# A change to a kernel

A Trainium2 kernel in Tile for eight cores. Each change is traced through the code before it is run; then its result is given, and at the end why.

## The inputs

From the reference program:

~~~python
kernel_name = 'mk_hybrid_d1_jaxref_r8_16f0fa'
~~~

The reference program's inputs, by name, type and shape, before any split over the cores:

~~~text
L0_attn_a_x: bfloat16 [8, 512, 128]
L0_attn_a_in_proj_w: bfloat16 [512, 128]
L0_attn_a_sel_proj_w: bfloat16 [2072, 128]
L0_attn_a_out_proj_w: bfloat16 [128, 512]
L0_attn_a_A_log: bfloat16 [8]
L0_attn_a_dt_bias: bfloat16 [8]
L0_attn_a_rms_weight: bfloat16 [512]
L0_attn_b_in_proj_w: bfloat16 [384, 128]
L0_attn_b_in_proj_b: bfloat16 [384]
L0_attn_b_out_proj_w: bfloat16 [128, 128]
L0_attn_b_out_proj_b: bfloat16 [128]
L0_ffn_weight: bfloat16 [128, 128]
L0_ffn_alpha: bfloat16 [1]
L0_ffn_bias: bfloat16 [128]
~~~

## The kernel

This version passes the check below.

~~~python
import math
import concourse.tile as tile
from concourse import mybir
F32 = mybir.dt.float32
BF16 = mybir.dt.bfloat16
AF = mybir.ActivationFunctionType
OP = mybir.AluOpType
AX = mybir.AxisListType
MM = OP.mult
NPE = 2
LAG = 3
def input_shard_spec() -> dict[str, tuple]:
    return {"L0_attn_a_x": (("core_a", "core_b", "hbm"), None, None)}
def kernel(tc: tile.TileContext, ins: dict, outs: list) -> None:
    nc = tc.nc
    V, S, G, T, Y = nc.vector, nc.scalar, nc.gpsimd, nc.tensor, nc.sync
    out = outs[0]
    x = ins["L0_attn_a_x"]
    win = ins["L0_attn_a_in_proj_w"]
    wsel = ins["L0_attn_a_sel_proj_w"]
    wout = ins["L0_attn_a_out_proj_w"]
    with (
        tc.sbuf_pool(name="sb", bufs=1) as sb,
        tc.sbuf_pool(name="wk", bufs=3) as wk,
        tc.psum_pool(name="pA", bufs=2) as pA,
        tc.psum_pool(name="pB", bufs=2) as pB,
        tc.psum_pool(name="pC", bufs=2) as pC,
        tc.psum_pool(name="pD", bufs=2) as pD,
    ):
        def ps(pool, shape, dtype=F32, name="p"):
            return pool.tile(shape, dtype, name=name, tag="p")
        S.preload_act_table_set("natural_log_exp_and_others")
        xa = sb.tile([128, 4, 128], BF16, name="xa")
        Y.dma_start(out=xa[:], in_=x[0].rearrange("(c p) d -> p c d", p=128))
        ws_n = sb.tile([24, 128], BF16, name="ws_n")
        Y.dma_start(out=ws_n[:], in_=wsel[2048:2072, :])
        dtb = sb.tile([128, 8], BF16, name="dtb")
        G.dma_start(out=dtb[:], in_=ins["L0_attn_a_dt_bias"][:].partition_broadcast(128))
        alog = sb.tile([128, 8], BF16, name="alog")
        G.dma_start(out=alog[:], in_=ins["L0_attn_a_A_log"][:].partition_broadcast(128))
        wu_n = sb.tile([128, 4, 128], BF16, name="wu_n")
        Y.dma_start(out=wu_n[:], in_=win.rearrange("(p b) d -> p b d", b=4))
        wc = sb.tile([128, 4, 2, 128], BF16, name="wc")
        wb = sb.tile([128, 4, 3, 128], BF16, name="wb")
        for hh in range(2):
            pr = slice(hh * 64, hh * 64 + 64)
            Y.dma_start(out=wc[pr], in_=wsel[1024:2048, :].rearrange("(g k i j) d -> k i g j d", k=2, i=64, j=2)[hh])
            Y.dma_start(out=wb[pr, :, 0:2], in_=wsel[0:1024, :].rearrange("(g k i j) d -> k i g j d", k=2, i=64, j=2)[hh])
        wo_n = sb.tile([128, 4, 128], BF16, name="wo_n")
        Y.dma_start(out=wo_n[:], in_=wout.rearrange("o (b p) -> o b p", p=128))
        xr = sb.tile([128, 4, 128], BF16, name="xr")
        Y.dma_start(out=xr[:], in_=x[0].rearrange("(p c) d -> p c d", c=4))
        vecs = sb.tile([8, 128], BF16, name="vecs")
        Y.dma_start(out=vecs[0:4], in_=ins["L0_attn_a_rms_weight"].rearrange("(a b) -> a b", b=128))
        Y.dma_start(out=vecs[4:7], in_=ins["L0_attn_b_in_proj_b"].rearrange("(a b) -> a b", b=128))
        Y.dma_start(out=vecs[7:8], in_=ins["L0_attn_b_out_proj_b"].rearrange("(a b) -> a b", b=128))
        wf_n = sb.tile([128, 128], BF16, name="wf_n")
        Y.dma_start(out=wf_n[:], in_=ins["L0_ffn_weight"][:, :])
        alpha = sb.tile([128, 1], BF16, name="alpha")
        Y.dma_start(out=alpha[:], in_=ins["L0_ffn_alpha"][:].partition_broadcast(128))
        fbias = sb.tile([128, 128], BF16, name="fbias")
        Y.dma_start(out=fbias[:], in_=ins["L0_ffn_bias"][:].partition_broadcast(128))
        bo_b = sb.tile([128, 128], BF16, name="bo_b")
        Y.dma_start(out=bo_b[:], in_=ins["L0_attn_b_out_proj_b"][:].partition_broadcast(128))
        wqkv_n = sb.tile([128, 3, 128], BF16, name="wqkv_n")
        Y.dma_start(out=wqkv_n[:], in_=ins["L0_attn_b_in_proj_w"].rearrange("(p b) d -> p b d", b=3))
        wbo_n = sb.tile([128, 128], BF16, name="wbo_n")
        Y.dma_start(out=wbo_n[:], in_=ins["L0_attn_b_out_proj_w"][:, :])
        onesb = sb.tile([128, 128], BF16, name="onesb")
        V.memset(onesb[:], 1.0)
        eps5 = sb.tile([128, 1], F32, name="eps5")
        V.memset(eps5[:], 1e-5)
        eps6 = sb.tile([128, 1], F32, name="eps6")
        V.memset(eps6[:], 1e-6)
        toff = sb.tile([128, 2, 32], F32, name="toff")
        V.memset(toff[:, 0], 0.0)
        V.memset(toff[:, 1], 0.25)
        TTa = sb.tile([128, 4, 128], BF16, name="TTa")
        V.memset(TTa[:], 0.0)
        TTb = sb.tile([128, 4, 128], BF16, name="TTb")
        V.memset(TTb[:], 0.0)
        idb = sb.tile([128, 128], BF16, name="idb")
        G.affine_select(out=idb[:], in_=onesb[:], pattern=[[-1, 128]], compare_op=OP.is_equal,
                        fill=0.0, base=0, channel_multiplier=1)
        tri = sb.tile([128, 128], BF16, name="tri")
        G.affine_select(out=tri[:], in_=onesb[:], pattern=[[1, 128]], compare_op=OP.is_ge,
                        fill=0.0, base=0, channel_multiplier=-1)
        sh1 = sb.tile([128, 128], BF16, name="sh1")
        G.affine_select(out=sh1[:], in_=onesb[:], pattern=[[-1, 128]], compare_op=OP.is_equal,
                        fill=0.0, base=-1, channel_multiplier=1)
        sh2 = sb.tile([128, 128], BF16, name="sh2")
        G.affine_select(out=sh2[:], in_=onesb[:], pattern=[[-1, 128]], compare_op=OP.is_equal,
                        fill=0.0, base=127, channel_multiplier=128)
        um = sb.tile([128, 128], BF16, name="um")
        zerob = sb.tile([128, 128], BF16, name="zerob")
        V.memset(zerob[:], 0.0)
        G.affine_select(out=um[:], in_=zerob[:], pattern=[[1, 128]], compare_op=OP.is_ge,
                        fill=-30000.0, base=0, channel_multiplier=-1)
        blk0 = sb.tile([128, 16], BF16, name="blk0")
        G.affine_select(out=blk0[:], in_=onesb[:, 0:16], pattern=[[-8, 16]], compare_op=OP.is_ge,
                        fill=0.0, base=0, channel_multiplier=1)
        blk = sb.tile([128, 16], BF16, name="blk")
        G.affine_select(out=blk[:], in_=blk0[:], pattern=[[8, 16]], compare_op=OP.is_ge,
                        fill=0.0, base=7, channel_multiplier=-1)
        oht = sb.tile([128, 8], BF16, name="oht")
        V.tensor_tensor(out=oht[:], in0=idb[:, 0:8], in1=idb[:, 8:16], op=OP.add)
        ohd = sb.tile([128, 8], BF16, name="ohd")
        V.tensor_copy(ohd[:, 0:2], oht[:, 0:2])
        V.tensor_tensor(out=ohd[:, 2:8], in0=oht[:, 2:8], in1=oht[:, 0:6], op=OP.subtract)
        pEs = [ps(pA, [128, 4, 128], name=f"pE{k}") for k in range(2)]
        for k in range(2):
            T.matmul(pEs[k][:], idb[:], um[:].unsqueeze(1).to_broadcast([128, 4, 128]), start=True, stop=False,
                     skip_group_check=True)
        def layernorm(src, dst):
            st = wk.tile([128, 4, 6], F32, name="bnst")
            mv = wk.tile([128, 4, 2], F32, name="bnmv")
            for c in range(4):
                V.bn_stats(out=st[:, c], in_=src[:, c])
                V.bn_aggr(out=mv[:, c], in_=st[:, c])
            lnv = wk.tile([128, 4], F32, name="lnv")
            S.activation(lnv[:], mv[:, :, 1], AF.Ln, bias=eps5[:])
            rs = wk.tile([128, 4], F32, name="rs")
            S.activation(rs[:], lnv[:], AF.Exp, scale=-0.5)
            for c in range(4):
                V.tensor_scalar(out=dst[:, c], in0=src[:, c], scalar1=mv[:, c, 0:1],
                                scalar2=rs[:, c:c + 1], op0=OP.subtract, op1=MM)
        def transpose4(src, pool):
            p = ps(pool, [128, 4, 128], BF16)
            for c in range(4):
                T.transpose(p[:, c], src[:, c], idb[:])
            return p
        def sm(name, shape=(128, 4, 8), dt=F32):
            return sb.tile(list(shape), dt, name=name)
        bc8 = lambda t: t[:].unsqueeze(1).to_broadcast([128, 4, 8])
        z1 = sb.tile([128, 4, 128], BF16, name="z1")
        layernorm(xa, z1)
        aneg = sm("aneg", (128, 8))
        S.activation(aneg[:], alog[:], AF.Exp)
        wsT = sb.tile([128, 24], BF16, name="wsT")
        p = ps(pD, [128, 24], BF16)
        T.transpose(p[:], ws_n[:], idb[0:24, 0:24])
        S.copy(wsT[:], p[:])
        zT = sb.tile([128, 4, 128], BF16, name="zT")
        p = ps(pD, [128, 4, 128], BF16)
        for c in range(4):
            ztr = T.transpose(p[:, c], z1[:, c], idb[:])
        V.tensor_copy(zT[:], p[:])
        psc = ps(pD, [128, 4, 24])
        for c in range(4):
            T.matmul(psc[:, c], zT[:, c], wsT[:], start=True, stop=True)
        ex = sm("ex", (128, 2, 4, 8))
        a0 = sm("a0")
        V.tensor_tensor(out=a0[:], in0=psc[:, :, 0:8], in1=bc8(dtb), op=OP.add)
        V.scalar_tensor_tensor(out=ex[:, 0], in0=a0[:], scalar=-1.0, in1=a0[:], op0=MM, op1=OP.min)
        V.tensor_scalar(out=ex[:, 1], in0=psc[:, :, 8:16], scalar1=-1.0, scalar2=80.0, op0=MM, op1=OP.min)
        ee = sm("ee", (128, 2, 4, 8))
        S.activation(ee[:], ex[:], AF.Exp)
        l1 = sm("l1")
        S.activation(l1[:], ee[:, 0], AF.Ln, bias=1.0)
        vv = sm("vv", (128, 3, 4, 8))
        V.scalar_tensor_tensor(out=vv[:, 0], in0=a0[:], scalar=0.0, in1=l1[:], op0=OP.max, op1=OP.add)
        V.tensor_tensor(out=vv[:, 1], in0=vv[:, 0], in1=psc[:, :, 16:24], op=MM)
        vh = sm("vh", (128, 2, 3, 4, 8), BF16)
        V.tensor_copy(vh[:, 0, 0:2], vv[:, 0:2])
        V.tensor_tensor(out=vh[:, 1, 0:2], in0=vv[:, 0:2], in1=vh[:, 0, 0:2], op=OP.subtract)
        pcum = ps(pC, [128, 2, 4, 8])
        for k in range(2):
            T.matmul(pcum[:], tri[:], vh[:, k, 0:2], start=(k == 0), stop=False, skip_group_check=True)
        for j in range(1, 4):
            for k in range(2):
                T.matmul(pcum[:, 1, j:4], onesb[:], vh[:, k, 1, 0:4 - j], start=False,
                         stop=(j == 3 and k == 1), skip_group_check=True)
        MAGIC = 12582912.0
        ya = sm("ya", (128, 2, 32))
        V.scalar_tensor_tensor(out=ya[:], in0=pcum[:, 1].rearrange("p c h -> p (c h)").unsqueeze(1).to_broadcast([128, 2, 32]),
                               scalar=1.0 / (2.0 * math.pi), in1=toff[:], op0=MM, op1=OP.add)
        kk = sm("kk", (128, 2, 32))
        V.tensor_scalar(out=kk[:], in0=ya[:], scalar1=MAGIC, scalar2=MAGIC, op0=OP.add, op1=OP.subtract)
        V.tensor_tensor(out=ya[:], in0=ya[:], in1=kk[:], op=OP.subtract)
        S.activation(TTa[:, :, 0:16].rearrange("p c (k h) -> p k c h", k=2),
                     ya[:].rearrange("p k (c h) -> p k c h", c=4), AF.Sin, scale=6.283185)
        reload = S.preload_act_table_set("natural_log_exp_and_others")
        tc.keep_in_program_order(reload)
        rest = tc.issue_after(reload.ins)
        rest.__enter__()
        p = transpose4(TTa, pD)
        TRa = sb.tile([128, 4, 128], BF16, name="TRa")
        V.tensor_copy(TRa[:], p[:])
        tdr = nc.dram_tensor("trig_rows", [16, 512], BF16)
        Y.dma_start(out=tdr[:, :], in_=TRa[0:16].rearrange("p c t -> p (c t)"))
        trig = sb.tile([128, 8, 2, 512], BF16, name="trig")
        for h in range(NPE, 8):
            Y.dma_start(out=trig[:, h], in_=tdr[:, :].rearrange("(k h) t -> h k t", k=2)[h].partition_broadcast(128))
        lam = sm("lam")
        V.tensor_scalar(out=lam[:], in0=ee[:, 1], scalar1=1.0, scalar2=None, op0=OP.add)
        V.reciprocal(out=lam[:], in_=lam[:])
        gam = sm("gam")
        V.tensor_tensor(out=gam[:], in0=lam[:], in1=vv[:, 0], op=MM)
        V.tensor_tensor(out=vv[:, 2], in0=vv[:, 0], in1=gam[:], op=OP.subtract)
        V.tensor_copy(vh[:, 0, 2], vv[:, 2])
        V.tensor_tensor(out=vh[:, 1, 2], in0=vv[:, 2], in1=vh[:, 0, 2], op=OP.subtract)
        ptot = ps(pC, [128, 2, 4, 8])
        for k in range(2):
            T.matmul(ptot[:, 0], onesb[:], vh[:, k, 0], start=(k == 0), stop=False, skip_group_check=True)
        for k in range(2):
            T.matmul(ptot[:, 1], sh1[:], vh[:, k, 2], start=False, stop=False, skip_group_check=True)
            T.matmul(ptot[:, 1, 0:3], sh2[:], vh[:, k, 2, 1:4], start=False, stop=(k == 1), skip_group_check=True)
        cumA = sm("cumA")
        V.scalar_tensor_tensor(out=cumA[:], in0=pcum[:, 0], scalar=-1.0, in1=bc8(aneg), op0=MM, op1=MM)
        V.tensor_copy(TTb[:, :, 0:8], cumA[:])
        V.tensor_tensor(out=TTb[:, :, 8:16], in0=cumA[:], in1=TTb[:, :, 0:8], op=OP.subtract)
        p = transpose4(TTb, pD)
        TRb = sb.tile([128, 4, 128], BF16, name="TRb")
        V.tensor_copy(TRb[:], p[:])
        ww = sm("ww")
        V.tensor_tensor(out=ww[:], in0=gam[:], in1=ptot[:, 1], op=OP.add)
        nd = sm("nd")
        V.tensor_scalar(out=ww[:], in0=ww[:], scalar1=1e-18, scalar2=None, op0=OP.max)
        lw = sm("lw")
        S.activation(lw[:], ww[:], AF.Ln)
        V.tensor_tensor(out=nd[:], in0=gam[:], in1=ww[:], op=OP.subtract)
        bs = sm("bs")
        V.tensor_tensor(out=bs[:], in0=lw[:], in1=cumA[:], op=OP.subtract)
        dec = sm("dec", (128, 3, 4, 8))
        V.scalar_tensor_tensor(out=dec[:, 2], in0=ptot[:, 0], scalar=-1.0, in1=bc8(aneg), op0=MM, op1=MM)
        V.tensor_tensor(out=dec[:, 0], in0=dec[:, 2], in1=bs[:], op=OP.add)
        V.tensor_copy(dec[:, 1], cumA[:])
        edec = sm("edec", (128, 3, 4, 8))
        S.activation(edec[:], dec[:], AF.Exp)
        wq = sm("wq", (128, 2, 4, 8), BF16)
        V.tensor_tensor(out=wq[:], in0=TTa[:, :, 0:16].rearrange("p c (k h) -> p k c h", k=2),
                        in1=edec[:, 0].unsqueeze(1).to_broadcast([128, 2, 4, 8]), op=MM)
        etot = sm("etot", dt=BF16)
        V.tensor_copy(etot[:], edec[:, 2])
        V.tensor_scalar(out=wb[:, :, 2], in0=wb[:, :, 0], scalar1=-1.0, scalar2=None, op0=MM)
        AT = sb.tile([128, 8, 3, 128], BF16, name="AT")
        with tc.issue_after(ztr.ins):
            for h in range(8):
                g, k = h // 2, (h % 2) * 64
                p = ps(pB, [128, 2, 128])
                T.matmul(p[:], wc[k:k + 64, g, 0], wb[k:k + 64, g, 0:2], start=True, stop=False)
                T.matmul(p[:], wc[k:k + 64, g, 1], wb[k:k + 64, g, 1:3], start=False, stop=True)
                S.copy(AT[:, h, 0:2], p[:])
                V.tensor_scalar(out=AT[:, h, 2], in0=p[:, 1], scalar1=-1.0, scalar2=None, op0=MM)
        wuT = sb.tile([128, 4, 128], BF16, name="wuT")
        p = transpose4(wu_n, pD)
        V.tensor_copy(wuT[:], p[:])
        u = sb.tile([128, 4, 512], BF16, name="u")
        def uproj(c):
            p = ps(pC, [128, 512])
            T.matmul(p[:], zT[:, c], wuT[:].rearrange("d b p -> d p b"), start=True, stop=True)
            S.copy(u[:, c], p[:])
        uq = sb.tile([128, 2, 3, 512], BF16, name="uq")
        Q = sb.tile([128, 3, 2, 512], BF16, name="Q")
        h8 = lambda ap: ap.rearrange("p (h q) -> p h q", h=8)
        def qstate(c):
            for k in range(2):
                V.tensor_tensor(out=h8(uq[:, k, c]), in0=h8(u[:, c]),
                                in1=wq[:, k, c].unsqueeze(2).to_broadcast([128, 8, 64]), op=MM)
                p = ps(pC, [128, 512])
                T.matmul(p[:], z1[:, c], uq[:, k, c], start=True, stop=(c == 0))
                if c:
                    tmp = wk.tile([128, 512], BF16, name="qtmp")
                    V.tensor_tensor(out=h8(tmp[:]), in0=h8(Q[:, c - 1, k]),
                                    in1=etot[:, c].unsqueeze(2).to_broadcast([128, 8, 64]), op=MM)
                    T.matmul(p[:], idb[:], tmp[:], start=False, stop=True)
                S.copy(Q[:, c, k], p[:])
        yd = sb.tile([128, 4, 8, 64], BF16, name="yd")
        yo = sb.tile([128, 3, 8, 64], BF16, name="yo")
        yT = sb.tile([128, 4, 512], BF16, name="yT")
        yq = sb.tile([128, 4, 512], BF16, name="yq")
        PRs = {}
        def decay(h):
            pe = pEs[h % 2]
            T.matmul(pe[:], ohd[:, h:h + 1].to_broadcast([128, 128]), TRb[:], start=False, stop=True,
                     skip_group_check=True)
            E = wk.tile([128, 4, 128], BF16, name="E")
            for c in range(4):
                S.activation(E[:, c], pe[:, c], AF.Exp, bias=bs[:, c, h:h + 1])
            DG = wk.tile([128, 4, 128], BF16, name="DG")
            G.tensor_tensor(out=DG[:], in0=idb[:].unsqueeze(1).to_broadcast([128, 4, 128]),
                            in1=nd[:, :, h:h + 1].to_broadcast([128, 4, 128]), op=MM)
            G.tensor_tensor(out=E[:], in0=E[:], in1=DG[:], op=OP.add)
            return E
        def rotate(h):
            zz = wk.tile([128, 2, 4, 128], BF16, name="zz")
            for k in range(2):
                if h < NPE:
                    p = ps(pC, [128, 4, 128])
                    T.matmul(p[:], idb[:, k * 8 + h:k * 8 + h + 1].to_broadcast([128, 128]), TRa[:],
                             start=True, stop=True)
                    V.tensor_tensor(out=zz[:, k], in0=zT[:], in1=p[:], op=MM)
                else:
                    V.tensor_tensor(out=zz[:, k], in0=zT[:], in1=trig[:, h, k].rearrange("p (c t) -> p c t", c=4), op=MM)
            PR = sb.tile([128, 2, 4, 128], BF16, name=f"PR{h}")
            p = ps(pB, [128, 4, 128])
            T.matmul(p[:], AT[:, h, 0], zz[:, 0], start=True, stop=False)
            T.matmul(p[:], AT[:, h, 2], zz[:, 1], start=False, stop=True)
            S.copy(PR[:, 0], p[:])
            p = ps(pB, [128, 4, 128])
            T.matmul(p[:], AT[:, h, 0], zz[:, 1], start=True, stop=False)
            T.matmul(p[:], AT[:, h, 1], zz[:, 0], start=False, stop=True)
            S.copy(PR[:, 1], p[:])
            PRs[h] = PR
            return zz, PR
        def inner(h, zz, PR, E):
            pg = ps(pC, [128, 4, 128])
            for c in range(4):
                T.matmul(pg[:, c], zz[:, 0, c], PR[:, 0, c], start=True, stop=False)
                T.matmul(pg[:, c], zz[:, 1, c], PR[:, 1, c], start=False, stop=True)
            M = wk.tile([128, 4, 128], BF16, name="M")
            V.tensor_tensor(out=M[:], in0=pg[:], in1=E[:], op=MM)
            py = ps(pD, [128, 4, 64])
            for c in range(4):
                T.matmul(py[:, c], M[:, c], u[:, c, h * 64:h * 64 + 64], start=True, stop=True)
            S.copy(yd[:, :, h], py[:])
        def off(h):
            PR = PRs[h]
            py = ps(pD, [128, 3, 64])
            hs = slice(h * 64, h * 64 + 64)
            for c in range(3):
                T.matmul(py[:, c], PR[:, 0, c + 1], Q[:, c, 0, hs], start=True, stop=False)
                T.matmul(py[:, c], PR[:, 1, c + 1], Q[:, c, 1, hs], start=False, stop=True)
            V.tensor_tensor(out=yo[:, :, h], in0=py[:],
                            in1=edec[:, 1, 1:4, h:h + 1].to_broadcast([128, 3, 64]), op=MM)
        def ytrans(b):
            p = ps(pD, [128, 4, 128])
            for c in range(4):
                T.matmul(p[:, c], yd[:, c, 2 * b:2 * b + 2].rearrange("p h q -> p (h q)"), idb[:],
                         start=True, stop=(c == 0), skip_group_check=True)
                if c:
                    T.matmul(p[:, c], yo[:, c - 1, 2 * b:2 * b + 2].rearrange("p h q -> p (h q)"), idb[:],
                             start=False, stop=True, skip_group_check=True)
            V.tensor_copy(yT[:, b].rearrange("p (c t) -> p c t", c=4), p[:])
            if b == 3:
                S.activation(yq[:, b].rearrange("p (c t) -> p c t", c=4), p[:], AF.Square)
            else:
                G.tensor_tensor(out=yq[:, b], in0=yT[:, b], in1=yT[:, b], op=MM)
        for h in range(8 + LAG):
            if h < 8:
                E = decay(h)
                zz, PR = rotate(h)
                if h == 0:
                    for c in range(4):
                        uproj(c)
                inner(h, zz, PR, E)
            if 0 < h < 4:
                qstate(h - 1)
            if h >= LAG:
                off(h - LAG)
                if (h - LAG) % 2 == 1:
                    ytrans((h - LAG) // 2)
        p = ps(pD, [128, 8], BF16)
        T.transpose(p[:], vecs[:], idb[0:8, 0:8])
        vecT = sb.tile([128, 8], F32, name="vecT")
        V.tensor_copy(vecT[:], p[:])
        p = transpose4(wo_n, pD)
        woT = sb.tile([128, 4, 128], BF16, name="woT")
        for b in range(4):
            V.tensor_scalar(out=woT[:, b], in0=p[:, b], scalar1=vecT[:, b:b + 1], scalar2=None, op0=MM)
        aw = sb.tile([128, 128], F32, name="aw")
        asum = sb.tile([128, 1], F32, name="asum")
        S.activation(aw[:], wf_n[:], AF.Abs, accum_out=asum[:])
        onesf = sb.tile([128, 128], F32, name="onesf")
        G.memset(onesf[:], 1.0)
        p = ps(pD, [128, 1])
        T.matmul(p[:], onesf[:], asum[:], start=True, stop=True)
        thr = sb.tile([128, 2], F32, name="thr")
        V.tensor_scalar(out=thr[:, 0:1], in0=p[:], scalar1=1.0 / 16384.0, scalar2=0.7, op0=MM, op1=MM)
        V.tensor_scalar(out=thr[:, 1:2], in0=thr[:, 0:1], scalar1=-1.0, scalar2=None, op0=MM)
        tn = sb.tile([128, 2, 128], BF16, name="tn")
        V.tensor_scalar(out=tn[:, 0], in0=wf_n[:], scalar1=thr[:, 0:1], scalar2=None, op0=OP.is_gt)
        V.tensor_scalar(out=tn[:, 1], in0=wf_n[:], scalar1=thr[:, 1:2], scalar2=None, op0=OP.is_lt)
        tern = sb.tile([128, 128], BF16, name="tern")
        V.tensor_tensor(out=tern[:], in0=tn[:, 0], in1=tn[:, 1], op=OP.subtract)
        V.tensor_scalar(out=tern[:], in0=tern[:], scalar1=alpha[:], scalar2=None, op0=MM)
        p = ps(pD, [128, 128], BF16)
        T.transpose(p[:], tern[:], idb[:])
        wtT = sb.tile([128, 128], BF16, name="wtT")
        V.tensor_copy(wtT[:], p[:])
        p = ps(pD, [128, 3, 128], BF16)
        for b in range(3):
            T.transpose(p[:, b], wqkv_n[:, b], idb[:])
        wqkvT = sb.tile([128, 128, 3], BF16, name="wqkvT")
        V.tensor_copy(wqkvT[:].rearrange("d p b -> d b p"), p[:])
        wqkvF = wqkvT[:].rearrange("d p b -> d (p b)")
        wvT = sb.tile([128, 8, 16], BF16, name="wvT")
        G.tensor_copy(wvT[:], wqkvF[:, 256:384].rearrange("p (h d) -> p d h", d=8))
        wbo_p = sb.tile([128, 8, 16], BF16, name="wbo_p")
        G.tensor_copy(wbo_p[:], wbo_n[:].rearrange("p (h d) -> p d h", d=8))
        p = ps(pD, [128, 2, 128], BF16)
        T.transpose(p[:, 0], wbo_n[:], idb[:])
        T.transpose(p[:, 1], wbo_p[:].rearrange("p d h -> p (d h)"), idb[:])
        wboT = sb.tile([128, 2, 128], BF16, name="wboT")
        V.tensor_copy(wboT[:], p[:])
        bvb = sb.tile([128, 128], BF16, name="bvb")
        V.tensor_copy(bvb[:], vecT[:, 6:7].to_broadcast([128, 128]))
        p = ps(pD, [128, 128])
        T.matmul(p[:], bvb[:], wboT[:, 0], start=True, stop=True)
        bof = sb.tile([128, 128], F32, name="bof")
        V.tensor_tensor(out=bof[:], in0=p[:], in1=bo_b[:], op=OP.add)
        fb4 = lambda: fbias[:].unsqueeze(1).to_broadcast([128, 4, 128])
        pss = ps(pC, [128, 4])
        pa = ps(pB, [128, 4, 128])
        for b in range(4):
            for c in range(4):
                lw_ = yT[:, b].rearrange("p (t c) -> p c t", c=4)[:, c]
                lq_ = yq[:, b].rearrange("p (t c) -> p c t", c=4)[:, c]
                T.matmul(pa[:, c], lw_, woT[:, b], start=(b == 0 and c == 0), stop=(b == 3 and c == 3), skip_group_check=True)
                T.matmul(pss[:, c:c + 1], lq_, onesb[:, 0:1], start=(b == 0 and c == 0), stop=(b == 3 and c == 3), skip_group_check=True)
        l2 = sb.tile([128, 4], F32, name="l2")
        S.activation(l2[:], pss[:], AF.Ln, bias=eps6[:], scale=1.0 / 512.0)
        r2 = sb.tile([128, 4], F32, name="r2")
        S.activation(r2[:], l2[:], AF.Exp, scale=-0.5)
        x1 = sb.tile([128, 4, 128], F32, name="x1")
        for c in range(4):
            V.scalar_tensor_tensor(out=x1[:, c], in0=pa[:, c], scalar=r2[:, c:c + 1], in1=xr[:, c],
                                   op0=MM, op1=OP.add)
        def ffn(src, dst):
            sbias = wk.tile([128, 4, 128], F32, name="sbias")
            G.tensor_tensor(out=sbias[:], in0=src[:], in1=fb4(), op=OP.add)
            z = wk.tile([128, 4, 128], BF16, name="zf")
            layernorm(src, z)
            p = transpose4(z, pD)
            zt = wk.tile([128, 4, 128], BF16, name="ztf")
            V.tensor_copy(zt[:], p[:])
            p = ps(pA, [128, 4, 128])
            for c in range(4):
                T.matmul(p[:, c], zt[:, c], wtT[:], start=True, stop=True)
            V.tensor_tensor(out=dst[:], in0=p[:], in1=sbias[:], op=OP.add)
        x2 = sb.tile([128, 4, 128], BF16, name="x2")
        ffn(x1, x2)
        x2r = sb.tile([128, 512], BF16, name="x2r")
        grp = [list(range(8))]
        with tc.collective(replica_groups=grp, shared_outs=[x2r[:]], sems=1) as cc:
            (recv,) = cc.sems
            inc = cc.remote_dma_broadcast_einops(
                x2r[:], x2[:].rearrange("p c d -> p (c d)"), remote_sem=recv,
                rearrange="R (S i) f -> S (R i) f")
            cc.wait_inc(recv, inc, acquire=[x2r[:]])
        x2v = x2r[:].rearrange("p (c d) -> p c d", c=4)
        z3 = sb.tile([128, 4, 128], BF16, name="z3")
        layernorm(x2v, z3)
        x2b = sb.tile([128, 4, 128], F32, name="x2b")
        G.tensor_tensor(out=x2b[:], in0=x2v, in1=bof[:].unsqueeze(1).to_broadcast([128, 4, 128]), op=OP.add)
        p = transpose4(z3, pD)
        z3D = sb.tile([128, 8, 2, 64], BF16, name="z3D")
        V.tensor_copy(z3D[:, :, 0].rearrange("p s (c i) -> p c s i", c=4), p[:].rearrange("p c (s i) -> p c s i", s=8))
        S.copy(z3D[:, :, 1].rearrange("p s (c i) -> p c s i", c=4), p[:].rearrange("p c (s i) -> p c s i", s=8))
        qT = sb.tile([128, 4, 128], BF16, name="qT")
        kT = sb.tile([128, 8, 64], BF16, name="kT")
        p = ps(pA, [128, 512])
        T.matmul(p[:], wqkvF[:, 0:128], z3D[:, :, 0], start=True, stop=True)
        S.activation(qT[:].rearrange("p a b -> p (a b)"), p[:], AF.Identity, bias=vecT[:, 4:5])
        p = ps(pA, [128, 512])
        T.matmul(p[:], wqkvF[:, 128:256], z3D[:, :, 0], start=True, stop=True)
        V.tensor_scalar(out=kT[:].rearrange("p a b -> p (a b)"), in0=p[:], scalar1=vecT[:, 5:6], scalar2=None, op0=OP.add)
        v = sb.tile([128, 8, 128], BF16, name="v")
        for half in range(2):
            p = ps(pB, [128, 4, 128])
            for q in range(4):
                s = half * 4 + q
                T.matmul(p[:, q], z3D[:, s].rearrange("p a b -> p (a b)"),
                         wvT[:], start=True, stop=True)
            S.copy(v[:, half * 4:half * 4 + 4], p[:])
        psS = ps(pC, [128, 4, 8, 16])
        for j in range(4):
            pr = wk.tile([128, 8, 2, 64], BF16, name="pr", bufs=4)
            V.tensor_tensor(out=pr[:], in0=qT[:, j].rearrange("p (a b) -> p a b", a=2).unsqueeze(1).to_broadcast([128, 8, 2, 64]),
                            in1=kT[:].unsqueeze(2).to_broadcast([128, 8, 2, 64]), op=MM)
            for s in range(8):
                T.matmul(psS[:, j, s], pr[:, s].rearrange("p a b -> p (a b)"), blk[:], start=True, stop=True)
        mx = sb.tile([128, 4, 16], F32, name="mx")
        V.tensor_reduce(out=mx[:], in_=psS[:].rearrange("p j s h -> p j h s"), axis=AX.X, op=OP.max)
        sd = sb.tile([128, 4, 8, 16], F32, name="sd")
        V.tensor_tensor(out=sd[:], in0=psS[:], in1=mx[:].unsqueeze(2).to_broadcast([128, 4, 8, 16]), op=OP.subtract)
        es = sb.tile([128, 4, 8, 16], BF16, name="es")
        S.activation(es[:], sd[:], AF.Exp, scale=1.0 / math.sqrt(8.0))
        psum = ps(pB, [128, 4, 16])
        for s in range(8):
            T.matmul(psum[:], idb[:], es[:, :, s], start=(s == 0), stop=(s == 7))
        rsum = sb.tile([128, 4, 16], F32, name="rsum")
        V.reciprocal(out=rsum[:], in_=psum[:])
        rsb = sb.tile([128, 4, 16], BF16, name="rsb")
        V.tensor_copy(rsb[:], rsum[:])
        pb = sb.tile([128, 4, 8, 16], BF16, name="pb")
        V.tensor_tensor(out=pb[:], in0=es[:], in1=rsb[:].unsqueeze(2).to_broadcast([128, 4, 8, 16]), op=MM)
        pT = ps(pD, [128, 4, 128])
        for j in range(4):
            pv = wk.tile([128, 8, 8, 16], BF16, name="pv", bufs=4)
            V.tensor_tensor(out=pv[:], in0=v[:].rearrange("p s (d h) -> p s d h", d=8),
                            in1=pb[:, j].unsqueeze(2).to_broadcast([128, 8, 8, 16]), op=MM)
            for s in range(8):
                T.matmul(pT[:, j], pv[:, s].rearrange("p d h -> p (d h)"), idb[:], start=(s == 0), stop=(s == 7))
        aT = sb.tile([128, 4, 8, 16], BF16, name="aT")
        S.copy(aT[:].rearrange("p c s i -> p s c i"), pT[:].rearrange("p j (s c i) -> p (j s) c i", s=2, c=4))
        p = ps(pA, [128, 4, 128])
        for c in range(4):
            T.matmul(p[:, c], aT[:, c].rearrange("p s i -> p (s i)"), wboT[:, 1], start=True, stop=True)
        x3 = sb.tile([128, 4, 128], F32, name="x3")
        V.tensor_tensor(out=x3[:], in0=p[:], in1=x2b[:], op=OP.add)
        x4 = sb.tile([128, 4, 128], BF16, name="x4")
        ffn(x3, x4)
        every = sb.tile([128, 8, 512], BF16, name="every")
        with tc.collective(replica_groups=grp, shared_outs=[every[:]], sems=1) as cc:
            (recv,) = cc.sems
            inc = cc.remote_dma_broadcast_einops(
                every[:], x4[:].rearrange("p c d -> p (c d)"), remote_sem=recv, repeat="R p f -> S p R f")
            cc.wait_inc(recv, inc, acquire=[every[:]])
        for s in range(8):
            eng = (Y, S)[s % 2]
            eng.dma_start(out=out[s].rearrange("(r i c) d -> i r (c d)", r=8, i=16),
                          in_=every[s * 16:(s + 1) * 16])
        rest.__exit__(None, None, None)
~~~

## The check

Each version is built for the chip and then run in the instruction-level simulator with its race detector on. The run must end, and the outputs must be finite and agree with the reference within bounds. A version can fail by a data race, a semaphore race, a deadlock, NaN or inf, wrong values, a read of memory that it has not written, or a refusal by the build. The simulator fills memory that was never written with NaN and refuses most reads of bytes that still belong to an earlier tile. Tile gives a tile its slot at its first write; tiles of one tag take their slots in the order in which the code first writes them, while other ready work may be reordered; a deadlock over slots is found when the kernel is built.

## Change 1, to the kernel above

~~~diff
--- before.py
+++ after.py
@@ -107,23 +107,28 @@
         ohd = sb.tile([128, 8], BF16, name="ohd")
         V.tensor_copy(ohd[:, 0:2], oht[:, 0:2])
         V.tensor_tensor(out=ohd[:, 2:8], in0=oht[:, 2:8], in1=oht[:, 0:6], op=OP.subtract)
-        pEs = [ps(pA, [128, 4, 128], name=f"pE{k}") for k in range(2)]
-        for k in range(2):
-            T.matmul(pEs[k][:], idb[:], um[:].unsqueeze(1).to_broadcast([128, 4, 128]), start=True, stop=False,
-                     skip_group_check=True)
-        def layernorm(src, dst):
+        def ln_stats(src):
             st = wk.tile([128, 4, 6], F32, name="bnst")
             mv = wk.tile([128, 4, 2], F32, name="bnmv")
             for c in range(4):
                 V.bn_stats(out=st[:, c], in_=src[:, c])
+            for c in range(4):
                 V.bn_aggr(out=mv[:, c], in_=st[:, c])
             lnv = wk.tile([128, 4], F32, name="lnv")
             S.activation(lnv[:], mv[:, :, 1], AF.Ln, bias=eps5[:])
             rs = wk.tile([128, 4], F32, name="rs")
             S.activation(rs[:], lnv[:], AF.Exp, scale=-0.5)
-            for c in range(4):
-                V.tensor_scalar(out=dst[:, c], in0=src[:, c], scalar1=mv[:, c, 0:1],
-                                scalar2=rs[:, c:c + 1], op0=OP.subtract, op1=MM)
+            return mv, rs
+        def layernorm(src, dst):
+            mv, rs = ln_stats(src)
+            nm = wk.tile([128, 4], F32, name="nm")
+            V.scalar_tensor_tensor(out=nm[:], in0=mv[:, :, 0], scalar=-1.0, in1=rs[:], op0=MM, op1=MM)
+            for c in range(4):
+                if c < 2:
+                    V.tensor_scalar(out=dst[:, c], in0=src[:, c], scalar1=mv[:, c, 0:1],
+                                    scalar2=rs[:, c:c + 1], op0=OP.subtract, op1=MM)
+                else:
+                    S.activation(dst[:, c], src[:, c], AF.Identity, bias=nm[:, c:c + 1], scale=rs[:, c:c + 1])
         def transpose4(src, pool):
             p = ps(pool, [128, 4, 128], BF16)
             for c in range(4):
@@ -132,22 +137,51 @@
         def sm(name, shape=(128, 4, 8), dt=F32):
             return sb.tile(list(shape), dt, name=name)
         bc8 = lambda t: t[:].unsqueeze(1).to_broadcast([128, 4, 8])
-        z1 = sb.tile([128, 4, 128], BF16, name="z1")
-        layernorm(xa, z1)
-        aneg = sm("aneg", (128, 8))
-        S.activation(aneg[:], alog[:], AF.Exp)
+        AT = sb.tile([128, 8, 3, 128], BF16, name="AT")
+        G.tensor_scalar(out=wb[:, :, 2], in0=wb[:, :, 0], scalar1=-1.0, scalar2=None, op0=MM)
+        pAT = {}
+        def amat(g):
+            p = ps(pB, [128, 2, 2, 128])
+            pAT[g] = p
+            for j in range(2):
+                for hh in range(2):
+                    k = hh * 64
+                    T.matmul(p[:, hh], wc[k:k + 64, g, j], wb[k:k + 64, g, j:j + 2],
+                             start=(j == 0 and hh == 0), stop=(j == 1 and hh == 1), skip_group_check=True)
+        def aevac(g, eng):
+            (S.copy if eng is S else V.tensor_copy)(AT[:, 2 * g:2 * g + 2, 0:2], pAT[g][:])
+            G.tensor_scalar(out=AT[:, 2 * g:2 * g + 2, 2], in0=AT[:, 2 * g:2 * g + 2, 1], scalar1=-1.0,
+                            scalar2=None, op0=MM)
+        u = sb.tile([128, 4, 512], BF16, name="u")
+        wuT = sb.tile([128, 4, 128], BF16, name="wuT")
+        def uproj(c, eng):
+            p = ps(pC, [128, 512])
+            T.matmul(p[:], zT[:, c], wuT[:].rearrange("d b (h r) -> d r b h", h=8), start=True, stop=True)
+            (S.copy if eng is S else V.tensor_copy)(u[:, c], p[:])
+        ET = mybir.EngineType
+        region = tc.manual_schedule(engines={ET.PE, ET.DVE, ET.Activation})
+        region.__enter__()
         wsT = sb.tile([128, 24], BF16, name="wsT")
         p = ps(pD, [128, 24], BF16)
         T.transpose(p[:], ws_n[:], idb[0:24, 0:24])
         S.copy(wsT[:], p[:])
+        pu = transpose4(wu_n, pA)
+        z1 = sb.tile([128, 4, 128], BF16, name="z1")
+        layernorm(xa, z1)
         zT = sb.tile([128, 4, 128], BF16, name="zT")
         p = ps(pD, [128, 4, 128], BF16)
-        for c in range(4):
-            ztr = T.transpose(p[:, c], z1[:, c], idb[:])
+        for c in (0, 2, 1, 3):
+            T.transpose(p[:, c], z1[:, c], idb[:])
         V.tensor_copy(zT[:], p[:])
+        S.copy(wuT[:], pu[:])
+        aneg = sm("aneg", (128, 8))
+        S.activation(aneg[:], alog[:], AF.Exp)
+        amat(0)
         psc = ps(pD, [128, 4, 24])
         for c in range(4):
             T.matmul(psc[:, c], zT[:, c], wsT[:], start=True, stop=True)
+        amat(1)
+        aevac(0, S)
         ex = sm("ex", (128, 2, 4, 8))
         a0 = sm("a0")
         V.tensor_tensor(out=a0[:], in0=psc[:, :, 0:8], in1=bc8(dtb), op=OP.add)
@@ -157,17 +191,21 @@
         S.activation(ee[:], ex[:], AF.Exp)
         l1 = sm("l1")
         S.activation(l1[:], ee[:, 0], AF.Ln, bias=1.0)
+        S.preload_act_table_set("trig_and_small")
+        aevac(1, S)
+        lam = sm("lam")
+        V.tensor_scalar(out=lam[:], in0=ee[:, 1], scalar1=1.0, scalar2=None, op0=OP.add)
         vv = sm("vv", (128, 3, 4, 8))
+        vh = sm("vh", (128, 2, 3, 4, 8), BF16)
         V.scalar_tensor_tensor(out=vv[:, 0], in0=a0[:], scalar=0.0, in1=l1[:], op0=OP.max, op1=OP.add)
         V.tensor_tensor(out=vv[:, 1], in0=vv[:, 0], in1=psc[:, :, 16:24], op=MM)
-        vh = sm("vh", (128, 2, 3, 4, 8), BF16)
         V.tensor_copy(vh[:, 0, 0:2], vv[:, 0:2])
         V.tensor_tensor(out=vh[:, 1, 0:2], in0=vv[:, 0:2], in1=vh[:, 0, 0:2], op=OP.subtract)
-        pcum = ps(pC, [128, 2, 4, 8])
+        uproj(0, V)
+        pcum = ps(pD, [128, 2, 4, 8])
         for k in range(2):
             T.matmul(pcum[:], tri[:], vh[:, k, 0:2], start=(k == 0), stop=False, skip_group_check=True)
-        for j in range(1, 4):
-            for k in range(2):
+            for j in range(1, 4):
                 T.matmul(pcum[:, 1, j:4], onesb[:], vh[:, k, 1, 0:4 - j], start=False,
                          stop=(j == 3 and k == 1), skip_group_check=True)
         MAGIC = 12582912.0
@@ -179,10 +217,12 @@
         V.tensor_tensor(out=ya[:], in0=ya[:], in1=kk[:], op=OP.subtract)
         S.activation(TTa[:, :, 0:16].rearrange("p c (k h) -> p k c h", k=2),
                      ya[:].rearrange("p k (c h) -> p k c h", c=4), AF.Sin, scale=6.283185)
-        reload = S.preload_act_table_set("natural_log_exp_and_others")
-        tc.keep_in_program_order(reload)
-        rest = tc.issue_after(reload.ins)
-        rest.__enter__()
+        S.preload_act_table_set("natural_log_exp_and_others")
+        amat(2)
+        cumA = sm("cumA")
+        V.scalar_tensor_tensor(out=cumA[:], in0=pcum[:, 0], scalar=-1.0, in1=bc8(aneg), op0=MM, op1=MM)
+        V.tensor_copy(TTb[:, :, 0:8], cumA[:])
+        V.tensor_tensor(out=TTb[:, :, 8:16], in0=cumA[:], in1=TTb[:, :, 0:8], op=OP.subtract)
         p = transpose4(TTa, pD)
         TRa = sb.tile([128, 4, 128], BF16, name="TRa")
         V.tensor_copy(TRa[:], p[:])
@@ -190,28 +230,40 @@
         Y.dma_start(out=tdr[:, :], in_=TRa[0:16].rearrange("p c t -> p (c t)"))
         trig = sb.tile([128, 8, 2, 512], BF16, name="trig")
         for h in range(NPE, 8):
-            Y.dma_start(out=trig[:, h], in_=tdr[:, :].rearrange("(k h) t -> h k t", k=2)[h].partition_broadcast(128))
-        lam = sm("lam")
-        V.tensor_scalar(out=lam[:], in0=ee[:, 1], scalar1=1.0, scalar2=None, op0=OP.add)
+            (Y, G)[h % 2 if h < 4 else 0].dma_start(
+                out=trig[:, h], in_=tdr[:, :].rearrange("(k h) t -> h k t", k=2)[h].partition_broadcast(128))
+        p = transpose4(TTb, pA)
+        TRb = sb.tile([128, 4, 128], BF16, name="TRb")
+        S.copy(TRb[:], p[:])
+        pEs = [ps(pA, [128, 4, 128], name=f"pE{k}") for k in range(2)]
+        bcasts = {}
+        def trigb(h, k):
+            p = ps(pC, [128, 4, 128])
+            T.matmul(p[:], idb[:, k * 8 + h:k * 8 + h + 1].to_broadcast([128, 128]), TRa[:],
+                     start=True, stop=True)
+            bcasts[h, k] = p
+        trigb(0, 0)
+        trigb(0, 1)
+        zz0 = wk.tile([128, 2, 4, 128], BF16, name="zz")
         V.reciprocal(out=lam[:], in_=lam[:])
         gam = sm("gam")
         V.tensor_tensor(out=gam[:], in0=lam[:], in1=vv[:, 0], op=MM)
         V.tensor_tensor(out=vv[:, 2], in0=vv[:, 0], in1=gam[:], op=OP.subtract)
         V.tensor_copy(vh[:, 0, 2], vv[:, 2])
         V.tensor_tensor(out=vh[:, 1, 2], in0=vv[:, 2], in1=vh[:, 0, 2], op=OP.subtract)
-        ptot = ps(pC, [128, 2, 4, 8])
+        for k in range(2):
+            V.tensor_tensor(out=zz0[:, k], in0=zT[:], in1=bcasts[0, k][:], op=MM)
+        ptot = ps(pD, [128, 2, 4, 8])
         for k in range(2):
             T.matmul(ptot[:, 0], onesb[:], vh[:, k, 0], start=(k == 0), stop=False, skip_group_check=True)
         for k in range(2):
             T.matmul(ptot[:, 1], sh1[:], vh[:, k, 2], start=False, stop=False, skip_group_check=True)
             T.matmul(ptot[:, 1, 0:3], sh2[:], vh[:, k, 2, 1:4], start=False, stop=(k == 1), skip_group_check=True)
-        cumA = sm("cumA")
-        V.scalar_tensor_tensor(out=cumA[:], in0=pcum[:, 0], scalar=-1.0, in1=bc8(aneg), op0=MM, op1=MM)
-        V.tensor_copy(TTb[:, :, 0:8], cumA[:])
-        V.tensor_tensor(out=TTb[:, :, 8:16], in0=cumA[:], in1=TTb[:, :, 0:8], op=OP.subtract)
-        p = transpose4(TTb, pD)
-        TRb = sb.tile([128, 4, 128], BF16, name="TRb")
-        V.tensor_copy(TRb[:], p[:])
+        aevac(2, S)
+        amat(3)
+        for k in range(2):
+            T.matmul(pEs[k][:], idb[:], um[:].unsqueeze(1).to_broadcast([128, 4, 128]), start=True, stop=False,
+                     skip_group_check=True)
         ww = sm("ww")
         V.tensor_tensor(out=ww[:], in0=gam[:], in1=ptot[:, 1], op=OP.add)
         nd = sm("nd")
@@ -219,12 +271,12 @@
         lw = sm("lw")
         S.activation(lw[:], ww[:], AF.Ln)
         V.tensor_tensor(out=nd[:], in0=gam[:], in1=ww[:], op=OP.subtract)
+        dec = sm("dec", (128, 3, 4, 8))
+        V.scalar_tensor_tensor(out=dec[:, 2], in0=ptot[:, 0], scalar=-1.0, in1=bc8(aneg), op0=MM, op1=MM)
+        V.tensor_copy(dec[:, 1], cumA[:])
         bs = sm("bs")
         V.tensor_tensor(out=bs[:], in0=lw[:], in1=cumA[:], op=OP.subtract)
-        dec = sm("dec", (128, 3, 4, 8))
-        V.scalar_tensor_tensor(out=dec[:, 2], in0=ptot[:, 0], scalar=-1.0, in1=bc8(aneg), op0=MM, op1=MM)
         V.tensor_tensor(out=dec[:, 0], in0=dec[:, 2], in1=bs[:], op=OP.add)
-        V.tensor_copy(dec[:, 1], cumA[:])
         edec = sm("edec", (128, 3, 4, 8))
         S.activation(edec[:], dec[:], AF.Exp)
         wq = sm("wq", (128, 2, 4, 8), BF16)
@@ -232,39 +284,23 @@
                         in1=edec[:, 0].unsqueeze(1).to_broadcast([128, 2, 4, 8]), op=MM)
         etot = sm("etot", dt=BF16)
         V.tensor_copy(etot[:], edec[:, 2])
-        V.tensor_scalar(out=wb[:, :, 2], in0=wb[:, :, 0], scalar1=-1.0, scalar2=None, op0=MM)
-        AT = sb.tile([128, 8, 3, 128], BF16, name="AT")
-        with tc.issue_after(ztr.ins):
-            for h in range(8):
-                g, k = h // 2, (h % 2) * 64
-                p = ps(pB, [128, 2, 128])
-                T.matmul(p[:], wc[k:k + 64, g, 0], wb[k:k + 64, g, 0:2], start=True, stop=False)
-                T.matmul(p[:], wc[k:k + 64, g, 1], wb[k:k + 64, g, 1:3], start=False, stop=True)
-                S.copy(AT[:, h, 0:2], p[:])
-                V.tensor_scalar(out=AT[:, h, 2], in0=p[:, 1], scalar1=-1.0, scalar2=None, op0=MM)
-        wuT = sb.tile([128, 4, 128], BF16, name="wuT")
-        p = transpose4(wu_n, pD)
-        V.tensor_copy(wuT[:], p[:])
-        u = sb.tile([128, 4, 512], BF16, name="u")
-        def uproj(c):
-            p = ps(pC, [128, 512])
-            T.matmul(p[:], zT[:, c], wuT[:].rearrange("d b p -> d p b"), start=True, stop=True)
-            S.copy(u[:, c], p[:])
+        region.__exit__(None, None, None)
+        aevac(3, S)
         uq = sb.tile([128, 2, 3, 512], BF16, name="uq")
         Q = sb.tile([128, 3, 2, 512], BF16, name="Q")
-        h8 = lambda ap: ap.rearrange("p (h q) -> p h q", h=8)
+        h8 = lambda ap: ap.rearrange("p (q h) -> p q h", h=8)
         def qstate(c):
             for k in range(2):
                 V.tensor_tensor(out=h8(uq[:, k, c]), in0=h8(u[:, c]),
-                                in1=wq[:, k, c].unsqueeze(2).to_broadcast([128, 8, 64]), op=MM)
+                                in1=wq[:, k, c].unsqueeze(1).to_broadcast([128, 64, 8]), op=MM)
                 p = ps(pC, [128, 512])
                 T.matmul(p[:], z1[:, c], uq[:, k, c], start=True, stop=(c == 0))
                 if c:
                     tmp = wk.tile([128, 512], BF16, name="qtmp")
                     V.tensor_tensor(out=h8(tmp[:]), in0=h8(Q[:, c - 1, k]),
-                                    in1=etot[:, c].unsqueeze(2).to_broadcast([128, 8, 64]), op=MM)
+                                    in1=etot[:, c].unsqueeze(1).to_broadcast([128, 64, 8]), op=MM)
                     T.matmul(p[:], idb[:], tmp[:], start=False, stop=True)
-                S.copy(Q[:, c, k], p[:])
+                (S.copy if k else V.tensor_copy)(Q[:, c, k], p[:])
         yd = sb.tile([128, 4, 8, 64], BF16, name="yd")
         yo = sb.tile([128, 3, 8, 64], BF16, name="yo")
         yT = sb.tile([128, 4, 512], BF16, name="yT")
@@ -278,18 +314,19 @@
             for c in range(4):
                 S.activation(E[:, c], pe[:, c], AF.Exp, bias=bs[:, c, h:h + 1])
             DG = wk.tile([128, 4, 128], BF16, name="DG")
-            G.tensor_tensor(out=DG[:], in0=idb[:].unsqueeze(1).to_broadcast([128, 4, 128]),
-                            in1=nd[:, :, h:h + 1].to_broadcast([128, 4, 128]), op=MM)
+            G.affine_select(out=DG[:], in_=nd[:, :, h:h + 1].to_broadcast([128, 4, 128]),
+                            pattern=[[0, 4], [-1, 128]], compare_op=OP.is_equal,
+                            fill=0.0, base=0, channel_multiplier=1)
             G.tensor_tensor(out=E[:], in0=E[:], in1=DG[:], op=OP.add)
             return E
         def rotate(h):
-            zz = wk.tile([128, 2, 4, 128], BF16, name="zz")
+            zz = zz0 if h == 0 else wk.tile([128, 2, 4, 128], BF16, name="zz")
             for k in range(2):
+                if h == 0:
+                    continue
                 if h < NPE:
-                    p = ps(pC, [128, 4, 128])
-                    T.matmul(p[:], idb[:, k * 8 + h:k * 8 + h + 1].to_broadcast([128, 128]), TRa[:],
-                             start=True, stop=True)
-                    V.tensor_tensor(out=zz[:, k], in0=zT[:], in1=p[:], op=MM)
+                    trigb(h, k)
+                    V.tensor_tensor(out=zz[:, k], in0=zT[:], in1=bcasts[h, k][:], op=MM)
                 else:
                     V.tensor_tensor(out=zz[:, k], in0=zT[:], in1=trig[:, h, k].rearrange("p (c t) -> p c t", c=4), op=MM)
             PR = sb.tile([128, 2, 4, 128], BF16, name=f"PR{h}")
@@ -312,15 +349,14 @@
             V.tensor_tensor(out=M[:], in0=pg[:], in1=E[:], op=MM)
             py = ps(pD, [128, 4, 64])
             for c in range(4):
-                T.matmul(py[:, c], M[:, c], u[:, c, h * 64:h * 64 + 64], start=True, stop=True)
+                T.matmul(py[:, c], M[:, c], h8(u[:, c])[:, :, h], start=True, stop=True)
             S.copy(yd[:, :, h], py[:])
         def off(h):
             PR = PRs[h]
             py = ps(pD, [128, 3, 64])
-            hs = slice(h * 64, h * 64 + 64)
             for c in range(3):
-                T.matmul(py[:, c], PR[:, 0, c + 1], Q[:, c, 0, hs], start=True, stop=False)
-                T.matmul(py[:, c], PR[:, 1, c + 1], Q[:, c, 1, hs], start=False, stop=True)
+                T.matmul(py[:, c], PR[:, 0, c + 1], h8(Q[:, c, 0])[:, :, h], start=True, stop=False)
+                T.matmul(py[:, c], PR[:, 1, c + 1], h8(Q[:, c, 1])[:, :, h], start=False, stop=True)
             V.tensor_tensor(out=yo[:, :, h], in0=py[:],
                             in1=edec[:, 1, 1:4, h:h + 1].to_broadcast([128, 3, 64]), op=MM)
         def ytrans(b):
@@ -341,8 +377,8 @@
                 E = decay(h)
                 zz, PR = rotate(h)
                 if h == 0:
-                    for c in range(4):
-                        uproj(c)
+                    for c in range(1, 4):
+                        uproj(c, S)
                 inner(h, zz, PR, E)
             if 0 < h < 4:
                 qstate(h - 1)
@@ -358,11 +394,11 @@
         woT = sb.tile([128, 4, 128], BF16, name="woT")
         for b in range(4):
             V.tensor_scalar(out=woT[:, b], in0=p[:, b], scalar1=vecT[:, b:b + 1], scalar2=None, op0=MM)
+        onesf = sb.tile([128, 128], F32, name="onesf")
+        G.memset(onesf[:], 1.0)
         aw = sb.tile([128, 128], F32, name="aw")
         asum = sb.tile([128, 1], F32, name="asum")
         S.activation(aw[:], wf_n[:], AF.Abs, accum_out=asum[:])
-        onesf = sb.tile([128, 128], F32, name="onesf")
-        G.memset(onesf[:], 1.0)
         p = ps(pD, [128, 1])
         T.matmul(p[:], onesf[:], asum[:], start=True, stop=True)
         thr = sb.tile([128, 2], F32, name="thr")
@@ -511,4 +547,3 @@
             eng = (Y, S)[s % 2]
             eng.dma_start(out=out[s].rearrange("(r i c) d -> i r (c d)", r=8, i=16),
                           in_=every[s * 16:(s + 1) * 16])
-        rest.__exit__(None, None, None)
~~~

### Trace

1. Hunks in order.
 - LayerNorm is split into `ln_stats`. There is a new `wk` tag `nm`, and c=2,3 are normalised on ScalarE. The `um` matmuls into `pEs` move later.
 - `AT` is rebuilt per pair: `amat(g)` fills one `[128, 2, 2, 128]` F32 tile of pB, and `aevac` copies it and negates it on GpSimd. `uproj` writes `u` in (q h) order. A `manual_schedule` region covers PE, DVE and Activation.
 - `pu` goes to pA. The transposes of z1 run in order 0,2,1,3. `aneg` is moved.
 - A trig table preload is added, `lam` moves, pcum moves to pD, and its matmul loops are nested differently.
 - `issue_after(reload)` is removed. `cumA` and `TTb` move earlier, and the TTb transpose uses pA.
 - Two trig DMAs are split over Y and G. `trigb`, `bcasts` and `zz0` are new, and ptot moves to pD.
 - `dec` is reordered, the old AT block is removed, and `h8` is changed with its users.
 - `DG` is made by `affine_select`. `uproj(1..3)` remains in the main loop, the `onesf` memset moves, and the final exit is removed.

2. LayerNorm. `nm = (mean * -1) * rs`, and `AF.Identity` with scale rs and bias nm gives x*rs - mean*rs, the same value. The new loop order (four `bn_stats`, then four `bn_aggr`) still writes each `st[:, c]` before its read. Per-partition scale and bias pointers are legal for ScalarE.

3. Slots of pD in the region, two banks: wsT 0, zT 1, psc 0, pcum 1, TTa 0, ptot 1. psc waits for `S.copy(wsT...)`, issued earlier. pcum waits for the zT copy. TTa waits for the last read of psc, `vv[:, 1]`, which stands earlier on DVE. ptot waits for `cumA`, the last reader of pcum, also earlier. No wait points forward.

4. Slots of pA: pu 0, TTb 1, pE0 0, pE1 1. pE0 needs the `wuT` copy and pE1 the `TRb` copy. Both stand on Activation before the `um` matmuls in the text. pC: uproj(0) 0, trigb(0,0) 1, trigb(0,1) 0. The third needs the DVE copy of u[:, 0], which precedes it. pB: amat(2) reuses the bank of amat(0), whose `aevac(0, S)` precedes; amat(3) reuses that of amat(1), evacuated by `aevac(1, S)`. These orders show no cycle.

5. Values of `uproj`. Feature row 4p+b with p = 16h+r is h*64 + (4r+b). The pattern "d r b h" emits column (4r+b)*8+h, which is (q h). `h8` reads q outer, h inner, and `h8(u[:, c])[:, :, h]` has 64 elements. wq `unsqueeze(1)` broadcasts over q. Q is kept in the same layout and `off` reads it likewise. Consistent.

6. pcum: at k=0 the first matmul starts the bank and j=1,2,3 add the previous chunks; at k=1 all add. The set of summands is unchanged, with the stop on the last instruction. `zz0` is written for k=0,1 before `rotate(0)` uses it, and `bcasts[1, k]` is written by `trigb` just before its read.

7. `DG`: the predicate p - j == 0 keeps nd on the diagonal and zero elsewhere. That equals idb times nd. Each GpSimd operand here is SBUF, and `aevac` negates from `AT`, not from PSUM, so the PSUM ban is respected.

8. `amat(0)` by hand, with its four matmuls:
 - j=0, hh=0: operands at partitions 0:64, out `p[:, 0]`, start=True.
 - j=0, hh=1: operands at partitions 64:128, out `p[:, 1]`, start=False.
 - j=1, hh=0: partitions 0:64, adds to `p[:, 0]`.
 - j=1, hh=1: partitions 64:128, adds to `p[:, 1]`, stop.
 The tile is 2*2*128*4 = 2048 bytes, exactly one bank on all 128 partitions. Do the bits come out right? The first start clears the whole bank and the hh=1 write then overwrites columns 256-511, so the sums are right if the matmuls are serial.

9. Are they serial? K=64 with start partitions 0 and 64 puts hh=0 and hh=1 in different row tiles of the array. The Trainium skill's PSUM page says different row tiles cannot access the same PSUM bank at the same time, that software must synchronise them, and that such writes to one bank × quadrant raise a collision, disjoint columns of the bank being no protection for engines. Here all four quadrants are shared, and each matmul streams 256 columns.

10. Does anything separate them? The region `manual_schedule(engines={ET.PE, ...})` fixes issue order only. Its instructions follow each other on PE with no semaphore between hh=0 and hh=1. Queue order is not enough: the TensorE page says matmuls of distinct row groups run concurrently, with starts about 4 ns apart, even though ends are in program order. A dependency between the two through `p` would be between two TensorE instructions and get queue order only, no wait. The columns `p[:, 0]` and `p[:, 1]` are also disjoint, and `skip_group_check=True` removes a group check rather than adding order.

11. The removed block allocated `p = ps(pB, [128, 2, 128])` inside `for h in range(8)`, so k=0 and k=64 wrote different tiles, hence different banks. Two successive matmuls of one tile had the same row tile. The new grouping drops that separation. amat(1), (2) and (3) repeat the pattern, so it occurs in each pair, starting with the first two matmuls of `amat(0)`.

12. Remaining places. tdr goes to `trig` by Y and G DMAs, each reading after the store through the tracked DRAM tensor; h=3 alone goes to G. The Sin is bracketed by the two table preloads. The Copy between them is a filler function of every set. Removing `issue_after(reload)` changes order only, since a load is placed before any activation that needs one. No read precedes its writer.

13. Weighing: layouts, slots and values close. The open fault is the two row tiles of `amat` writing one PSUM bank with nothing ordering them but the PE queue; it is met at `amat(0)`, ahead of any output. The forecast is a reported PSUM bank conflict. The doubt is whether the race detector models concurrent row tiles; if it does not, the version would likely pass.

Verdict before the run: it fails with a data race (chance of passing: 27 in 100).

### Result

The version failed with a data race.

~~~text
concourse.bass_interp.WorkerRaceCondition: Worker process crashed during simulation: 1 (exit code 1), 2 (exit code 1), 3 (exit code 1), 4 (exit code 1), 5 (exit code 1), 6 (exit code 1), 7 (exit code 1), 8 (exit code 1)
Worker 1 raised bass_rust.PsumBankConflict: PSUM bank conflict (core 0): PE WRITE(p_231) and the earlier PE WRITE(p_231) both use PSUM bank 2, partitions 0-31, and nothing orders them: the earlier instruction is PE instruction #20 and engine PE is only synchronized with PE instructions through #2. PSUM collision: two Tensor Engine matmuls from different row tiles (stationary operands at SBUF partitions 0 and 64, tiling mode 64x128) write the same PSUM bank quadrant (partitions 0-127 and 0-127) without ordering. The PE array runs different row tiles of one tiling mode concurrently; on trn2 this [cut]
Prior Instruction I-232 :  PE Matmult wait:S[DMAHW4_88]>=16 out=[dt.float32@p_231_set:[[512, 128], [1, 256]]] in=[dt.bfloat16@wb_124_set:[[1536, 64], [1, 256]], dt.bfloat16@wc_123_set:[[1024, 64], [1, 128]]] start_tensor_calc=True stop_tensor_calc=False tile_size=(64, 128) tile_position=(0, 0) ldweights=False  layer=timed_kernel
Current Instruction I-233 :  PE Matmult wait:S[DMAHW6_88]>=16 out=[dt.float32@p_231_set+256:[[512, 128], [1, 256]]] in=[dt.bfloat16@wb_124_set+98304:[[1536, 64], [1, 256]], dt.bfloat16@wc_123_set+65536:[[1024, 64], [1, 128]]] start_tensor_calc=False stop_tensor_calc=False tile_size=(64, 128) tile_position=(64, 0) ldweights=False  layer=timed_kernel
Prior Instruction Traceback:
File "kernel.py", line 179, in kernel
amat(0)
File "kernel.py", line 149, in amat
T.matmul(p[:, hh], wc[k:k + 64, g, j], wb[k:k + 64, g, j:j + 2],
~~~

## Trying a fix

Steps 9 to 11 found this: PE instruction #20 and the next write p_231, PSUM bank 2, with stationary operands at partitions 0 and 64. The printed message is cut. A repair must give every bank one row tile; pairing equal halves of two groups keeps four bank-sized tiles.

~~~diff
--- before.py
+++ after.py
@@ -141,15 +141,17 @@
         G.tensor_scalar(out=wb[:, :, 2], in0=wb[:, :, 0], scalar1=-1.0, scalar2=None, op0=MM)
         pAT = {}
-        def amat(g):
+        def amat(t):
             p = ps(pB, [128, 2, 2, 128])
-            pAT[g] = p
+            pAT[t] = p
+            g0, k = t // 2 * 2, (t % 2) * 64
             for j in range(2):
-                for hh in range(2):
-                    k = hh * 64
-                    T.matmul(p[:, hh], wc[k:k + 64, g, j], wb[k:k + 64, g, j:j + 2],
-                             start=(j == 0 and hh == 0), stop=(j == 1 and hh == 1), skip_group_check=True)
-        def aevac(g, eng):
-            (S.copy if eng is S else V.tensor_copy)(AT[:, 2 * g:2 * g + 2, 0:2], pAT[g][:])
-            G.tensor_scalar(out=AT[:, 2 * g:2 * g + 2, 2], in0=AT[:, 2 * g:2 * g + 2, 1], scalar1=-1.0,
+                for gg in range(2):
+                    T.matmul(p[:, gg], wc[k:k + 64, g0 + gg, j], wb[k:k + 64, g0 + gg, j:j + 2],
+                             start=(j == 0 and gg == 0), stop=(j == 1 and gg == 1), skip_group_check=True)
+        def aevac(t, eng):
+            g0 = t // 2 * 2
+            at = AT[:].rearrange("p (g k) a b -> p g k a b", k=2)[:, g0:g0 + 2, t % 2]
+            (S.copy if eng is S else V.tensor_copy)(at[:, :, 0:2], pAT[t][:])
+            G.tensor_scalar(out=at[:, :, 2], in0=at[:, :, 1], scalar1=-1.0,
                             scalar2=None, op0=MM)
         u = sb.tile([128, 4, 512], BF16, name="u")
~~~

All four matmuls of a tile now start at the same partition, so no bank is written by two row tiles between evacuations. Tile t holds heads 2*g0 + t % 2 and the one two above, and the four calls cover all eight heads once. Slots, sizes and engine order stay. The new risks are the strided view of AT and a fault later in the long region that the early stop hid; both weigh less than the cure. Chance of passing: 83 in 100.

The patched version passed the check.

The pass confirms that with each `amat` tile on one row tile the reported conflict is gone and that the check finds no second fault behind it; the version was not run on a chip. This cures the fault without added order and gives up only the pairing of neighbouring heads in one tile. "A repair must give every bank one row tile" is too strong: a completed wait between the two row tiles would also serve. The untouched hunks were not tested singly.

## Why change 1 failed

The Trainium skill's PSUM page gives the rule: different row tiles may not access one PSUM bank at the same time, and software has to order them. Before the change each `h` took its own `[128, 2, 128]` tile of pB, so the two row tiles had different banks. On a chip such writes raise the collision error, measured at 4 or more fp32 columns per matmul; here each has 256 (this kernel: not run).

The trace in hindsight. Steps 9 to 11 hold and decided it: distinct row tiles, one bank, only PE queue order between them, and a removed block that gave each `h` its own tile.

Step 13's doubt, whether the detector models concurrent row tiles, is settled: it does. Step 10's account is borne out by the message, in which the second matmul waits on a DMA count alone. The slots, layouts and values that steps 2 to 8 and 12 closed are consistent with the pass of the patched version, which changed only `amat` and `aevac`; no second fault appeared.

To carry over. When a change packs several small-K matmuls into one PSUM tile, list the start partition of each stationary operand: matmuls from different row tiles of one tiling mode that write the same partition quadrant need different banks or an ordering stronger than the TensorE queue, even for disjoint columns.
